# A change to a kernel

A Trainium2 kernel in raw Bass. Each change is traced through the code before it is run; then its result is given, and at the end why.

## The inputs

The reference program's inputs, by name, type and shape:

~~~text
L0_attn_x: float32 [8, 512, 128]
L0_attn_Wq: float32 [128, 1024]
L0_attn_Wk: float32 [128, 1024]
L0_attn_Wv: float32 [128, 1024]
L0_attn_pre_proj: float32 [16, 16]
L0_attn_post_proj: float32 [16, 16]
L0_attn_mem_k: float32 [16, 16, 64]
L0_attn_mem_v: float32 [16, 16, 64]
L0_attn_Wo: float32 [1024, 128]
L0_attn_bo: float32 [128]
L0_ffn_W1: float32 [8, 128, 256]
L0_ffn_b1: float32 [8, 256]
L0_ffn_W3: float32 [8, 128, 256]
L0_ffn_b3: float32 [8, 256]
L0_ffn_W2: float32 [8, 256, 128]
L0_ffn_b2: float32 [8, 128]
L0_ffn_Wg: float32 [128, 8]
L0_ffn_bg: float32 [8]
L0_ffn_Wf: float32 [128, 128]
L0_ffn_bf: float32 [128]
L1_attn_norm_w: float32 [128]
L1_attn_norm_b: float32 [128]
L1_attn_qkv_w: float32 [384, 128]
L1_attn_qkv_b: float32 [384]
L1_attn_proj_w: float32 [128, 128]
L1_attn_proj_b: float32 [128]
L1_ffn_Wr: float32 [128, 8]
L1_ffn_W1: float32 [8, 128, 512]
L1_ffn_b1: float32 [8, 512]
L1_ffn_W2: float32 [8, 512, 128]
L1_ffn_b2: float32 [8, 128]
~~~

## The kernel

This version passes the check below. Parts that the changes do not touch are left out, as marked.

~~~python
import itertools
from contextlib import ExitStack
import numpy as np
import concourse.bass as bass
from concourse import mybir
F32 = mybir.dt.float32
F32R = mybir.dt.float32r
U32 = mybir.dt.uint32
BF16 = mybir.dt.bfloat16
ALU = mybir.AluOpType
ACT = mybir.ActivationFunctionType
AX = mybir.AxisListType
P = 128
B, T, C = 8, 512, 128
NT = T // P
H, DH, NM = 16, 64, 16
HC = H * DH // P
NIT = H // 2
E0, HID0 = 8, 256
E1, HID1 = 8, 512
HM1 = HID1 // P
CAP = int(T / E1 * 1.25)
ROWS_E = B * CAP
NS = ROWS_E // P
HALF = ROWS_E // 2
SLOTS = E1 * ROWS_E
THROWN = 8192.0
PICKS = 2 * NT
EPS = 1e-5
MASKED = -3.3895313892515355e38
KEYS = NM + T
UNITS = 2 * NT
BLOCKS = B * NT
# ... lines 34 to 38 left out
KEEP_AT = (0, 144, 416, 816, 1344)
TURN_AT = (0, 128, 384, 768, 1280)
PARTS = ((0, 0), (0, 1), (1, 0))
assert C == P and NS * P == ROWS_E and E1 == B and TILES0 % NT == 0
class Signal:
    def __init__(self, sem, per_row, preset=0):
        self.sem, self.per_row, self.preset = sem, per_row, preset
    def at(self, b, n):
        return b * self.per_row + (n + self.preset)
def build(nc, x, Wq, Wk, Wv, pre, post, mem_k, mem_v, Wo, bo, W1, b1, W3, b3, W2, b2, Wg, bg, Wf, bf,
          norm_w, norm_b, qkv_w, qkv_b, proj_w, proj_b, Wr, V1, c1, V2, c2, out, x0_slots, y0_slots, x_slots, y_slots):
    with ExitStack() as ctx:
        def sb(name, shape, dt=F32):
            return ctx.enter_context(nc.sbuf_tensor(name, shape, dt))
        def ps(name, shape):
            return ctx.enter_context(nc.psum_tensor(name, shape, F32))
        def sem(name):
            return ctx.enter_context(nc.semaphore(name))
# ... lines 57 to 79 left out
        before = sb("before", [P, P], BF16)
# ... lines 81 to 102 left out
        def v1_hl(e, w):
            return w13_hl[:, (e + 4) % E1, w, :]
# ... lines 105 to 157 left out
        def flat(a):
            return a[:, :, :].rearrange("p a n -> p (a n)")
# ... lines 160 to 243 left out
        def sig(name, per_row, preset=0):
            return Signal(sem(name), per_row, preset)
        def sig0(name, preset=0):
            return Signal(sem(name), 0, preset)
# ... lines 248 to 357 left out
        def bank(i):
            return sc[:, i, :]
        mbs = [mb[:, :], bank(4)]
        def score_slot(u):
            t = u % NT
            n = NM + P * (t + 1)
            if n > 512:
                return sc[:, 0:2, :].rearrange("p a n -> p (a n)")[:, 512 - NM - 256:512 - NM - 256 + n], n
            return bank(2 + t)[:, 0:n], n
        def keep_slot(a, u):
            return a[:, KEEP_AT[u % NT]:KEEP_AT[u % NT + 1]]
        def turn_slot(a, u):
            return a[:, TURN_AT[u % NT]:TURN_AT[u % NT + 1]]
        def entry(name, it):
            if name == "keys0":
                return 4 * it + 1 if it == 0 else 4 * it
            if name == "values1":
                return 4 * it + 5 if it < NIT - 1 else 4 * it + 4
            return 4 * it + {"keys1": 2, "values0": 3}[name]
        def misc_done(b, it, name):
            return misc_ready.sem, misc_ready.at(b, entry(name, it))
        def misc_left(b, it, name):
            return misc_free.sem, misc_free.at(b, entry(name, it))
        SCATTER_AT = ((6, 2), (6, 3), (6, 5), (6, 6), (6, 7), (7, 0), (7, 2), (7, 3))
        G_COPIED, R_COPIED, SU_COPIES, SU_BIASES = 2, 3, 9, 10
        N_M, N_N, N_S, N_V, N_B = 4, 14, 15, 2, 4
        @block.sync
        def _(sp):
            def row(a):
                return a.rearrange("(a n) -> a n", a=1)
            def column(a):
                return a.rearrange("(p a) -> p a", a=1)
            def heads_by_half(a, half):
                return a.rearrange("(c two) k -> two c k", two=2)[half:half + 1].to_broadcast([DH, HC, H])
# ... lines 392 to 441 left out
            def store_y0(q):
                sp.wait_ge(y0_ready, q + 1)
                sp.dma_start(y0_slots[q * T:(q + 1) * T].rearrange("(s p) c -> p s c", p=P),
                             y0_sb[q % 2].rearrange("p (s c) -> p s c", c=C)).then_inc(y0_stored[q % 2], 16)
# ... lines 446 to 454 left out
            def keep_xn1(b):
                sp.wait_ge(xn1_ready.sem, xn1_ready.at(b - 1, 1))
                sp.dma_start(xn_all[:, bass.ds(b - 1, 1), :].rearrange("p o n -> p (o n)"), flat(xn1)
                             ).then_inc(xn1_kept.sem, 16)
            def next_xn(b):
                sp.wait_ge(xnT_ps.sem, xnT_ps.at(b, 1))
                sp.dma_start(flat(xn), xn_all[:, bass.ds(b + 1, 1), :].rearrange("p o n -> p (o n)")
                             ).then_inc(xn_loaded.sem, 16)
# ... lines 463 to 475 left out
            def store_y(e):
                sp.wait_ge(y_ready.sem, e + 1)
                sp.dma_start(y_slots[e * ROWS_E:(e + 1) * ROWS_E].rearrange("(s p) c -> p s c", p=P), y_sb[e % 2]
                             ).then_inc(y_stored[e % 2], 16)
# ... lines 480 to 497 left out
        def _(pool):
# ... lines 499 to 551 left out
            def y0_bias(q):
                pool.wait_ge(y0_copied, q + 1)
                for j in range(NT):
                    e = pool.value_load(tile_e[0:1, NT * q + j:NT * q + j + 1], min_val=0, max_val=E0 - 1)
                    y = y0_sb[q % 2][:, j * C:(j + 1) * C]
                    ins = pool.tensor_tensor(y, y, b2f_b[:, bass.ds(e, 1), :].rearrange("p o c -> p (o c)"), ALU.add)
                ins.then_inc(y0_ready, 1)
# ... lines 559 to 570 left out
            def split(dst, src):
                n = next(casts)
                pool.tensor_copy(dst[0], src).then_inc(cast_done, 1)
                pool.wait_ge(cast_done, n)
                return pool.tensor_tensor(dst[1], src, dst[0], ALU.subtract)
            def split_m(it, k):
                split([mt_hl[:, it, k, w, :] for w in range(2)], mt_all[:, it, k, :]).then_inc(mt_split, 1)
            def split_v1(e):
                split([v1_hl(e, w) for w in range(2)], v1[e]).then_inc(v1_split.sem, 1)
            def next_g(it, k):
                pool.tensor_copy(k_hl[:, :, k, 0:NM], g_hl[:, it % NIT, k, :, :]).then_inc(g_ready[k].sem, 1)
# ... lines 582 to 595 left out
                def each(a):
                    return a.unsqueeze(1).to_broadcast([P, 2, NT, E1])
                def as_picks(i):
                    return picked[:, i, :, :].rearrange("p (k t) e -> p k t e", k=2)
# ... lines 600 to 633 left out
            def scatter(n):
                pool.indirect_dma_start(
                    out=x_slots, out_offset=bass.IndirectOffsetOnAxis(ap=put_at[:, n:n + 1], axis=0),
                    in_=xn1[:, n % NT, :], in_offset=None, bounds_check=SLOTS - 1, oob_is_err=False
                    ).then_inc(scattered.sem, 16)
            def root(b):
                pool.wait_ge(var_ready.sem, var_ready.at(b - 1, 1))
                pool.tensor_tensor(rstd[:, 0:NT], veps[:, 0:NT], neghalf[:, 0:NT], ALU.pow).then_inc(rstd_ready.sem, 1)
            def normalise(b, n, u):
# ... lines 643 to 653 left out
                pool.tensor_scalar(attn_mem[:, t, 2 * (it % NIT) + head // NT, :], src[:, 0:NM],
                                   rden[:, t:t + 1], 1.0, ALU.mult, ALU.mult).then_inc(mem_kept.sem, 1)
            def row(b, tail, last=False):
                def norm(it, u):
                    v = it * UNITS + u
                    normalise(b, v + 1, v)
                def gather0(n):
                    pool.indirect_dma_start(
                        out=y0_pick[:, n // NT, n % NT, :], out_offset=None, in_=y0_slots,
                        in_offset=bass.IndirectOffsetOnAxis(ap=put0[:, n:n + 1], axis=0)).then_inc(y0_taken.sem, 16)
                routing = picks(b) if tail else None
                for it in range(NIT):
                    for u in range(UNITS):
                        if it or u or tail:
                            norm(it, u - 1)
                        if not tail and it + 1 < NIT and u in (2, 5):
                            split_m(it + 1, int(u == 5))
                        if last and 1 <= it <= 4 and u == 5:
                            if it == 1:
                                pool.wait_ge(v_in, 16 * (2 * E1 + 1))
                            split_v1(it - 1)
                        if u == 0:
                            pool.wait_ge(sc_ready.sem, sc_ready.at(b, it * UNITS))
                            pool.nop(nofuse=True)
                            next_g(it, 1)
                        if u == 4:
                            pool.wait_ge(sc_ready.sem, sc_ready.at(b, it * UNITS + 4))
                            pool.nop(nofuse=True)
                            next_g(it + 1, 0)
                        if it == 0 and u == 7:
                            if tail:
                                pool.wait_ge(z0_ready.sem, z0_ready.at(b - 1, 1))
                            pool.nop(nofuse=True)
                            pool.tensor_copy(put0[:, :], take0[:, bass.ds(b, 1), :].rearrange("p o n -> p (o n)"))
                            pool.drain()
                        if 1 <= it <= 4 and u in (3, 6):
                            gather0(2 * (it - 1) + (u == 6))
                        if tail and it == 1 and u == 2:
                            root(b)
                        if tail and (it, u) in ((5, 5), (5, 6), (5, 7), (6, 0), (6, 1)):
                            next(routing)
                        if tail and (it, u) in SCATTER_AT:
                            scatter(SCATTER_AT.index((it, u)))
            row(0, False)
# ... lines 698 to 724 left out
        def _(act):
            def copied(dst, src, stage, scale=1.0):
                act.wait_ge(su_pe, stage)
                act.activation(dst, src, ACT.Copy, scale=scale).then_inc(su_act, 1)
            def folds(first, dst):
                with act.Fori(0, 2) as i:
                    for j in range(2):
                        act.wait_ge(chunk_read.sem, (2 * HC) * i + ((first + j + 2) * HC))
                        act.activation(dst[:, bass.ds(4 * i + 2 * j, 2), :, :].rearrange("p a k c -> p (a k c)"),
                                       bank(j), ACT.Copy).then_inc(fold_copied.sem, 1)
# ... lines 735 to 752 left out
            copied(g_all[:, :, :, :].rearrange("p a k m -> p (a k m)"), bank(3)[:, 0:H * NM], G_COPIED)
            folds(4, n_all)
            copied(r_all[:, :, :].rearrange("p a c -> p (a c)"), bank(2)[:, 0:2 * C], R_COPIED)
            act.wait_ge(routed0, 1)
            for q, src in enumerate((mb[:, :], bank(4), bank(0), bank(1))):
                copied(w2f[:, 2 * q:2 * q + 2, :, :].rearrange("p e m c -> p (e m c)"), src, 4 + q, scale=0.5)
            for q, src in enumerate((bank(3), sa[:, :])):
                copied(b2f_b[:, 4 * q:4 * q + 4, :].rearrange("p e c -> p (e c)"), src, 8 + q)
            def high0(q):
                act.wait_ge(xg0_turned, q + 1)
                if q >= 2:
                    act.wait_ge(up0_ps, 2 * (q - 1))
                act.activation(x0T_hl[q % 2][0], tr[:, :], ACT.Copy).then_inc(x0T_high, 1)
            def tanh0(d):
                act.wait_ge(hu0_ready, d + 1)
                if d >= 2:
                    act.wait_ge(hh0T_ps, d - 1)
                act.activation(hh0[d % 2], hu0[d % 2], ACT.Tanh, scale=0.5).then_inc(th0_ready, 1)
            def turned0(d):
                act.wait_ge(hh0T_ps, d + 1)
                if d >= 2:
                    act.wait_ge(y0_ps, d - 1)
                act.activation(hh0T[d % 2], sa[:, :], ACT.Copy).then_inc(hh0T_ready, 1)
            def y0_out(q):
                act.wait_ge(y0_ps, 2 * q + 2)
                if q >= 2:
                    act.wait_ge(y0_stored[q % 2], 16 * (q // 2))
                act.activation(y0_sb[q % 2], mbs[q % 2], ACT.Copy).then_inc(y0_copied, 1)
            high0(0)
            for d in range(DUOS0 + 3):
                if d % 2 == 0 and d // 2 + 1 < GROUPS0:
                    high0(d // 2 + 1)
                if 1 <= d <= DUOS0:
                    tanh0(d - 1)
                if 2 <= d < DUOS0 + 2:
                    turned0(d - 2)
                if d >= 4 and d % 2 == 0:
                    y0_out(d // 2 - 2)
            def evacuate(b, it, name, dst):
                act.wait_ge(*misc_done(b, it, name))
                return act.activation(dst, mb[:, :], ACT.Copy)
            def x_turned(b):
                act.wait_ge(xnT_ps.sem, xnT_ps.at(b, 1))
                act.activation(xnT[:, :], mb[:, :], ACT.Copy).then_inc(xnT_ready.sem, 1)
            def x_highs(b):
                act.wait_ge(xnT_ready.sem, xnT_ready.at(b, 1))
                act.wait_ge(sc_ready.sem, sc_ready.at(b, 0))
                act.activation(x_hl[:, 0, :], xnT[:, :], ACT.Copy).then_inc(x_high.sem, 1)
            def keys(b, it, k):
                evacuate(b, it, f"keys{k}", k_hl[:, 0, k, NM:KEYS]).then_inc(key_high.sem, 1)
            def exps(b, n, u):
                t = u % NT
                src, w = score_slot(u)
                act.wait_ge(nmax_ready.sem, nmax_ready.at(b, n))
                act.activation(keep_slot(ex, u), src, ACT.Exp, bias=nmax[:, t:t + 1]).then_inc(exp_done.sem, 1)
            def turned(b, n, u):
                t = u % NT
                act.wait_ge(tr_ready.sem, tr_ready.at(b, n))
                act.wait_ge(av_done.sem, av_done.at(b, n - 4))
                act.activation(turn_slot(attnT, u), tr[:, 0:P * (t + 1)], ACT.Copy).then_inc(attnT_ready.sem, 1)
            def mem_turned(b, g):
                act.wait_ge(memT_ps.sem, memT_ps.at(b, g + 1))
                act.activation(memT[:, :], mb[:, :], ACT.Copy).then_inc(memT_ready.sem, 1)
            def row_tail(b):
                act.wait_ge(z0_ready.sem, z0_ready.at(b - 1, 1))
                act.activation(sg[:, :, :], facc[:, :, :], ACT.Tanh, scale=0.5).then_inc(gate_tanh.sem, 1)
                yield
                mem_turned(b - 1, 1)
                yield
                act.wait_ge(xn1T_ps.sem, xn1T_ps.at(b - 1, 1))
                act.activation(xn1T[:, :], mb[:, :], ACT.Copy).then_inc(xn1T_ready.sem, 1)
                yield
                act.wait_ge(logit_ready.sem, logit_ready.at(b - 1, 1))
                act.activation(pr1[:, :, :], lg1[:, :, :], ACT.Exp).then_inc(gexp_done.sem, 1)
                yield
                act.wait_ge(pos_ps.sem, pos_ps.at(b - 1, 1))
                act.activation(pos[:, :, :].rearrange("p t e -> p (t e)"), mb[:, 0:NT * E1], ACT.Copy
                               ).then_inc(pos_ready.sem, 1)
                yield
            ACT_TAIL = {(0, 1): 1, (0, 2): 1, (2, 2): 1, (3, 6): 1, (5, 2): 1}
            def row(b, tail, last=False):
                rest = row_tail(b) if tail else None
                if tail:
                    turned(b, -2, -3)
                keys(b, 0, 0)
                if tail:
                    turned(b, -1, -2)
                for it in range(NIT):
                    for u in range(UNITS):
                        v = it * UNITS + u
                        if it == NIT - 1 and u == 7 and not last:
                            x_highs(b + 1)
                        exps(b, v + 1, v)
                        if it == 0 and u < 3:
                            if u == 0 and tail:
                                turned(b, 0, -1)
                        else:
                            turned(b, v - 2, v - 3)
                        if u == 0:
                            keys(b, it, 1)
                        if u == 1 or u == 6:
                            k = int(u == 6)
                            act.wait_ge(av_done.sem, av_done.at(b, it * UNITS + (k - 1) * NT))
                            evacuate(b, it, f"values{k}", wv[:, :, k, :]).then_inc(misc_free.sem, 1)
                            if it == NIT - 1 and u == 6 and not last:
                                x_turned(b + 1)
                        if u == 4 and it + 1 < NIT:
                            keys(b, it + 1, 0)
                        if it == 4 and u == 3:
                            mem_turned(b, 0)
                        if tail:
                            for _ in range(ACT_TAIL.get((it, u), 0)):
                                next(rest)
            x_turned(0)
            x_highs(0)
            row(0, False)
            with act.Fori(1, B - 1) as b:
                row(b, True)
            row(B - 1, True, last=True)
            for u in (-3, -2, -1):
                turned(B, u + 1, u)
            for _ in row_tail(B):
                pass
            def high(e):
                act.wait_ge(xg_turned.sem, e + 1)
                if e >= 2:
                    act.wait_ge(up_ps.sem, HM1 * (e - 1))
                act.activation(xT_hl[e % 2][0][:, 0:T], tr[:, :], ACT.Copy)
                act.activation(xT_hl[e % 2][0][:, T:ROWS_E], sa[:, 0:P], ACT.Copy).then_inc(xT_ready.sem, 1)
            def relu(e, m):
                act.wait_ge(up_ps.sem, HM1 * e + m + 1)
                if e >= 2:
                    act.wait_ge(down_ps.sem, e - 1)
                act.activation(hid[e % 2][m].rearrange("p (h n) -> p h n", h=2), sc[:, 2 * (m % 2):2 * (m % 2) + 2, 0:HALF],
                               ACT.Relu, bias=c1c[:, e, m:m + 1]).then_inc(up_act.sem, 1)
            high(0)
            for e in range(E1):
                relu(e, 0)
                if e + 1 < E1:
                    high(e + 1)
                relu(e, 2)
            def hnorm(r):
                act.wait_ge(hn_ready.sem, r + 1)
                act.wait_ge(hT_ps.sem, r + 1)
                act.activation(hnT[r % 2], bank(0), ACT.Copy).then_inc(hT_ready.sem, 1)
            hnorm(0)
            for r in range(B + 1):
                if r < B:
                    act.wait_ge(v_ps.sem, r + 1)
                    act.activation(vT[r % 2], bank(1), ACT.Identity, bias=v_bias[:, 0:1]).then_inc(vT_ready.sem, 1)
                    act.wait_ge(cmax_ready.sem, r + 1)
                    act.activation(cw[:, r % 2, :], tr[:, 0:C], ACT.Exp, bias=cmax[:, r % 2:r % 2 + 1], scale=float(1.0 / np.sqrt(T))
                                   ).then_inc(cexp_done.sem, 1)
                    if r + 1 < B:
                        hnorm(r + 1)
                if r:
                    act.wait_ge(z_ready.sem, r)
                    act.activation(zg, z, ACT.Tanh, scale=0.5).then_inc(z_tanh.sem, 1)
                if r < B:
                    act.wait_ge(cwT_ps.sem, r + 1)
                    act.activation(cwT[:, r % 2, :], sa[:, 0:C], ACT.Copy).then_inc(cwT_ready.sem, 1)
                    act.wait_ge(aT_ps.sem, r + 1)
                    act.activation(aT[r % 2], bank(2), ACT.Copy).then_inc(aT_ready.sem, 1)
        @block.vector
        def _(dve):
            for s in (chunk_read, fold_copied):
                dve.memset(den[:, 0:1], 0.0).then_inc(s.sem, s.preset)
                dve.drain()
            for i in range(2):
                blocks = range(16 * i, 16 * i + 16)
                half = slice(16 * i, 16 * i + 16)
                dve.wait_ge(x_in[i], 16)
                for t in blocks:
                    dve.bn_stats(stats[:, t, :], xn_all[:, t // NT, (t % NT) * C:(t % NT + 1) * C])
                dve.drain()
                for t in blocks:
                    dve.bn_aggr(mv[:, t, :], stats[:, t, :])
                dve.drain()
                dve.tensor_scalar(veps[:, half], mv[:, half, 1], EPS, None, ALU.add).then_inc(var0_ready, 1)
            for t in range(BLOCKS):
                if t % 16 == 0:
                    dve.wait_ge(rstd0_ready, t // 16 + 1)
                xb = xn_all[:, t // NT, (t % NT) * C:(t % NT + 1) * C]
                ins = dve.tensor_scalar(xb, xb, mv[:, t, 0:1], rstd[:, t:t + 1], ALU.subtract, ALU.mult)
                if t % NT == NT - 1:
                    ins.then_inc(xn0_ready, 1)
            def top2(pr, lg, rank, red_, a, b_, ties, n, exps):
                dve.drain()
                dve.tensor_reduce(red_, lg, AX.X, ALU.max)
                dve.drain()
                dve.tensor_tensor(lg, lg, red_.unsqueeze(2).to_broadcast([P, n, E0]), ALU.subtract).then_inc(exps[0], 1)
                dve.wait_ge(exps[1], exps[2])
                dve.tensor_reduce(red_, pr, AX.X, ALU.add)
                dve.drain()
                dve.reciprocal(red_, red_)
                dve.drain()
                dve.tensor_tensor(pr, pr, red_.unsqueeze(2).to_broadcast([P, n, E0]), ALU.mult)
                dve.drain()
                other = pr.unsqueeze(2).to_broadcast([P, n, E0, E0])
                own = pr.unsqueeze(3).to_broadcast([P, n, E0, E0])
                dve.tensor_tensor(a, other, own, ALU.is_gt)
                dve.tensor_tensor(b_, other, own, ALU.is_equal)
                dve.drain()
                dve.tensor_tensor(b_, b_, ties.unsqueeze(1).to_broadcast([P, n, E0, E0]), ALU.mult)
                dve.drain()
                dve.tensor_tensor(a, a, b_, ALU.add)
                dve.drain()
                dve.tensor_reduce(rank, a, AX.X, ALU.add)
                dve.drain()
            dve.wait_ge(loaded_v, 16 * N_V)
            dve.wait_ge(consts, 1)
            for i in range(2):
                half = slice(16 * i, 16 * i + 16)
# ... lines 966 to 971 left out
            def by_block(i, k):
                return ids0[:, i, k * BLOCKS:(k + 1) * BLOCKS]
            def weigh(k):
                if k == 0:
                    dve.tensor_scalar(pk0, rank0, 0.5, None, ALU.is_lt)
                else:
                    dve.tensor_scalar(pk0, rank0, 1.0, None, ALU.is_equal)
                dve.drain()
                dve.tensor_tensor(pm0, pk0, pr0, ALU.mult)
                dve.drain()
                dve.tensor_reduce(by_block(0, k), pm0, AX.X, ALU.add)
                dve.drain()
# ... lines 984 to 1022 left out
            def scale_chunks(first, src, col):
                with dve.Fori(0, 2) as i:
                    for j in range(2):
                        for c in range(HC):
                            dve.wait_ge(chunk_read.sem, (2 * HC) * i + ((first + j) * HC + c + 1))
                            dve.nop(nofuse=True)
                            dve.tensor_tensor(scaled[:, c, :, :], src[:, c, :].unsqueeze(1).to_broadcast([P, 4, C]),
                                              col[:, c, bass.ds(8 * i + 4 * j, 4)].unsqueeze(2).to_broadcast([P, 4, C]),
                                              ALU.mult).then_inc(chunk_ready, 1)
# ... lines 1032 to 1051 left out
            def low0(q):
                dve.wait_ge(x0T_high, q + 1)
                dve.tensor_tensor(x0T_hl[q % 2][1], tr[:, :], x0T_hl[q % 2][0], ALU.subtract).then_inc(x0T_low, 1)
            def hidden0(d):
                dve.wait_ge(up0_ps, d + 1)
                if d >= 2:
                    dve.wait_ge(hu0_ready, d - 1)
                for j in range(2):
                    e = dve.value_load(tile_e[0:1, 2 * d + j:2 * d + j + 1], min_val=0, max_val=E0 - 1)
                    ins = dve.tensor_tensor(hb0[d % 2][:, j, :], bank(2 * (d % 2) + j),
                                            b13_b[:, bass.ds(e, 1), :].rearrange("p o n -> p (o n)"), ALU.add)
                ins.then_inc(hb0_ready, 1)
            def silu0(d):
                dve.wait_ge(th0_ready, d + 1)
                dve.scalar_tensor_tensor(out=hh0[d % 2], in0=hh0[d % 2], scalar=1.0, in1=hu0[d % 2],
                                         op0=ALU.add, op1=ALU.mult).then_inc(hh0_ready, 1)
# ... lines 1068 to 1077 left out
            def x_lows(b):
                dve.wait_ge(x_high.sem, x_high.at(b, 1))
                dve.tensor_tensor(x_hl[:, 1, :], xnT[:, :], x_hl[:, 0, :], ALU.subtract).then_inc(x_low.sem, 1)
            def keys_low(b, it, k):
                dve.wait_ge(key_high.sem, key_high.at(b, 2 * it + k + 1))
                dve.nop(nofuse=True)
                dve.tensor_tensor(k_hl[:, 1, k, NM:KEYS], mb[:, :], k_hl[:, 0, k, NM:KEYS], ALU.subtract
                                  ).then_inc(misc_free.sem, 1)
            def top(b, n, u):
                t = u % NT
                src, w = score_slot(u)
                dve.wait_ge(sc_ready.sem, sc_ready.at(b, n))
                dve.nop(nofuse=True)
                dve.max(top8[:, t, :], src).then_inc(top_done.sem, 1)
                dve.wait_ge(top_done.sem, top_done.at(b, n))
                dve.tensor_scalar(nmax[:, t:t + 1], top8[:, t, 0:1], -1.0, None, ALU.mult
                                  ).then_inc(nmax_ready.sem, 1)
            def keep(b, n, u):
                t = u % NT
                src, w = score_slot(u)
                dve.wait_ge(exp_done.sem, exp_done.at(b, n))
                dve.wait_ge(mem_kept.sem, mem_kept.at(b, n - 4))
                dve.scalar_tensor_tensor(out=keep_slot(kept, u), in0=src, scalar=top8[:, t, 7:8],
                                         in1=keep_slot(ex, u), op0=ALU.is_ge, op1=ALU.mult,
                                         accum_out=den[:, t:t + 1]).then_inc(kept_ready.sem, 1)
                dve.wait_ge(kept_ready.sem, kept_ready.at(b, n))
                dve.reciprocal(rden[:, t:t + 1], den[:, t:t + 1]).then_inc(rden_ready.sem, 1)
            def row_tail(b):
                r = b - 1
                dve.wait_ge(y0_taken.sem, y0_taken.at(r, 16 * PICKS))
                for t in range(NT):
                    dve.scalar_tensor_tensor(out=facc[:, t, :], in0=y0_pick[:, 0, t, :], scalar=p0_pick[:, bass.ds(r, 1), t],
                                             in1=bf_b[:, :], op0=ALU.mult, op1=ALU.add)
                yield
                dve.drain()
                for t in range(NT):
                    ins = dve.scalar_tensor_tensor(out=facc[:, t, :], in0=y0_pick[:, 1, t, :],
                                                   scalar=p0_pick[:, bass.ds(r, 1), NT + t],
                                                   in1=facc[:, t, :], op0=ALU.mult, op1=ALU.add)
                ins.then_inc(z0_ready.sem, 1)
                yield
                dve.wait_ge(gate_tanh.sem, gate_tanh.at(r, 1))
                dve.scalar_tensor_tensor(out=sg[:, :, :], in0=sg[:, :, :], scalar=1.0, in1=facc[:, :, :], op0=ALU.add, op1=ALU.mult)
                yield
                dve.drain()
                dve.wait_ge(s0_ready.sem, s0_ready.at(r, 1))
                dve.scalar_tensor_tensor(out=sg[:, :, :], in0=sg[:, :, :], scalar=0.5,
                                         in1=sa[:, :].rearrange("p (t c) -> p t c", t=NT),
                                         op0=ALU.mult, op1=ALU.mult).then_inc(sa_read.sem, 1)
                yield
                x1 = x1_all[:, bass.ds(r, 1), :].rearrange("p o n -> p (o n)")
                dve.drain()
                dve.tensor_tensor(x1, flat(sg), x1, ALU.add)
                yield
                dve.drain()
                for t in range(NT):
                    dve.bn_stats(stats[:, t, :], x1_all[:, bass.ds(r, 1), t * C:(t + 1) * C].rearrange("p o n -> p (o n)"))
                yield
                dve.drain()
                for t in range(NT):
                    dve.bn_aggr(mv[:, t, :], stats[:, t, :])
                dve.drain()
                dve.tensor_scalar(veps[:, 0:NT], mv[:, 0:NT, 1], EPS, None, ALU.add).then_inc(var_ready.sem, 1)
                yield
                dve.wait_ge(rstd_ready.sem, rstd_ready.at(r, 1))
                for t in range(NT):
                    ins = dve.tensor_scalar(xn1[:, t, :], x1_all[:, bass.ds(r, 1), t * C:(t + 1) * C].rearrange("p o n -> p (o n)"),
                                            mv[:, t, 0:1], rstd[:, t:t + 1], ALU.subtract, ALU.mult)
                ins.then_inc(xn1_ready.sem, 1)
                yield
                dve.wait_ge(logit_ps.sem, logit_ps.at(r, 1))
                dve.tensor_copy(lg1[:, :, :], mb[:, 0:NT * E1].rearrange("p (t e) -> p t e", t=NT)
                                ).then_inc(lg1_read.sem, 1)
                dve.drain()
                dve.tensor_reduce(red[:, 0:NT], lg1[:, :, :], AX.X, ALU.max)
                dve.drain()
                dve.tensor_tensor(lg1[:, :, :], lg1[:, :, :], red[:, 0:NT].unsqueeze(2).to_broadcast([P, NT, E1]),
                                  ALU.subtract).then_inc(logit_ready.sem, 1)
                yield
                dve.wait_ge(gexp_done.sem, gexp_done.at(r, 1))
                dve.tensor_reduce(red[:, 0:NT], pr1[:, :, :], AX.X, ALU.add)
                dve.drain()
                dve.reciprocal(red[:, 0:NT], red[:, 0:NT])
                yield
                dve.drain()
                dve.tensor_tensor(pr1[:, :, :], pr1[:, :, :], red[:, 0:NT].unsqueeze(2).to_broadcast([P, NT, E1]), ALU.mult)
                yield
                dve.drain()
                other = pr1[:, :, :].unsqueeze(2).to_broadcast([P, NT, E1, E1])
                own = pr1[:, :, :].unsqueeze(3).to_broadcast([P, NT, E1, E1])
                dve.tensor_tensor(cmpa[:, :, :, :], other, own, ALU.is_gt)
                dve.tensor_tensor(cmpb[:, :, :, :], other, own, ALU.is_equal)
                yield
                dve.drain()
                dve.tensor_tensor(cmpb[:, :, :, :], cmpb[:, :, :, :],
                                  ties1[:, :, :].unsqueeze(1).to_broadcast([P, NT, E1, E1]), ALU.mult)
                yield
                dve.drain()
                dve.tensor_tensor(cmpa[:, :, :, :], cmpa[:, :, :, :], cmpb[:, :, :, :], ALU.add)
                yield
                dve.drain()
                dve.tensor_reduce(rank1[:, :, :], cmpa[:, :, :, :], AX.X, ALU.add)
                dve.drain()
                dve.tensor_scalar(chosen[:, :, :], rank1[:, :, :], 1.5, None, ALU.is_lt).then_inc(chosen_ready.sem, 1)
                yield
                dve.wait_ge(scattered.sem, scattered.at(r, 16 * PICKS))
                dve.wait_ge(xn1_kept.sem, xn1_kept.at(r, 16))
                yield
            DVE_TAIL = {(0, 0): 1, (0, 1): 1, (0, 2): 1, (0, 3): 1, (0, 5): 1, (0, 7): 1, (1, 0): 1, (1, 3): 1,
                        (3, 3): 1, (3, 7): 1, (4, 0): 1, (4, 1): 1, (4, 2): 1, (4, 4): 1, (4, 6): 1, (7, 7): 1}
            def row(b, tail, last=False):
                rest = row_tail(b) if tail else None
                if tail:
                    keep(b, 0, -1)
                keys_low(b, 0, 0)
                for it in range(NIT):
                    for u in range(UNITS):
                        v = it * UNITS + u
                        top(b, v + 1, v)
                        if it == NIT - 1 and u == 7 and not last:
                            x_lows(b + 1)
                        if v:
                            keep(b, v, v - 1)
                        if u == 1:
                            keys_low(b, it, 1)
                        if u == 5 and it + 1 < NIT:
                            keys_low(b, it + 1, 0)
                        if tail:
                            for _ in range(DVE_TAIL.get((it, u), 0)):
                                next(rest)
            dve.wait_ge(x1_in, 16)
            x_lows(0)
            row(0, False)
            with dve.Fori(1, B - 1) as b:
                row(b, True)
            row(B - 1, True, last=True)
            keep(B, 0, -1)
            for _ in row_tail(B):
                pass
            def stats1(r):
                for t in range(NT):
                    dve.bn_stats(stats[:, (r % 2) * NT + t, :], xn_all[:, r, t * C:(t + 1) * C])
                dve.drain()
                for t in range(NT):
                    dve.bn_aggr(mv1[:, r, t, :], stats[:, (r % 2) * NT + t, :])
                dve.drain()
                dve.tensor_scalar(veps1[:, r, :], mv1[:, r, :, 1], EPS, None, ALU.add).then_inc(var1_ready.sem, 1)
            def low(e):
                dve.wait_ge(xT_ready.sem, e + 1)
                dve.tensor_tensor(xT_hl[e % 2][1][:, 0:T], tr[:, :], xT_hl[e % 2][0][:, 0:T], ALU.subtract)
                dve.tensor_tensor(xT_hl[e % 2][1][:, T:ROWS_E], sa[:, 0:P], xT_hl[e % 2][0][:, T:ROWS_E], ALU.subtract
                                  ).then_inc(xT_low.sem, 1)
            def relu(e, m):
                dve.wait_ge(up_ps.sem, HM1 * e + m + 1)
                if e >= 2:
                    dve.wait_ge(down_ps.sem, e - 1)
                dve.tensor_scalar(hid[e % 2][m].rearrange("p (h n) -> p h n", h=2), sc[:, 2 * (m % 2):2 * (m % 2) + 2, 0:HALF],
                                  c1c[:, e, m:m + 1], 0.0, ALU.add, ALU.max).then_inc(up_dve.sem, 1)
            def y_of(e):
                dve.wait_ge(down_ps.sem, e + 1)
                if e >= 2:
                    dve.wait_ge(y_stored[e % 2], 16 * (e // 2))
                c2_e = c2_b[:, e, :].unsqueeze(1)
                dve.tensor_tensor(y_sb[e % 2][:, 0:NT, :], mbs[0].rearrange("p (s c) -> p s c", c=C),
                                  c2_e.to_broadcast([P, NT, C]), ALU.add)
                dve.tensor_tensor(y_sb[e % 2][:, NT:NS, :], mbs[1][:, 0:C].rearrange("p (s c) -> p s c", c=C),
                                  c2_e.to_broadcast([P, NS - NT, C]), ALU.add).then_inc(y_ready.sem, 1)
            dve.wait_ge(xn1_kept.sem, xn1_kept.at(B, 0))
            dve.wait_ge(v_in, 16 * (2 * E1 + 1))
            stats1(0)
            low(0)
            for e in range(E1):
                relu(e, 1)
                if e:
                    y_of(e - 1)
                if e + 1 < E1:
                    low(e + 1)
                    stats1(e + 1)
                relu(e, 3)
            def hnorm(r):
                dve.wait_ge(rstd1_ready.sem, r + 1)
                if r >= 2:
                    dve.wait_ge(hT_ps.sem, r - 1)
                for t in range(NT):
                    ins = dve.tensor_scalar(hn[r % 2][:, t, :], xn_all[:, r, t * C:(t + 1) * C], mv1[:, r, t, 0:1],
                                            rstd1[:, r, t:t + 1], ALU.subtract, ALU.mult)
                ins.then_inc(hn_ready.sem, 1)
            hnorm(0)
            y_of(E1 - 1)
            for r in range(B + 1):
                last = r - 1
                if r < B:
                    dve.wait_ge(qk_ps.sem, r + 1)
                    for j in range(2):
                        ins = dve.tensor_tensor(
                            qk[r % 2][:, 2 * j:2 * j + 2, :, :].rearrange("p t a c -> p t (a c)"),
                            mbs[j].rearrange("p (t n) -> p t n", t=2),
                            qk_bias[:, :, :].rearrange("p a c -> p (a c)").unsqueeze(1).to_broadcast([P, 2, 2 * C]), ALU.add)
                    ins.then_inc(qk_ready.sem, 1)
                if r:
                    dve.wait_ge(proj_ps.sem, r)
                    dve.tensor_tensor(s1[last % 2], bank(3), s1[last % 2], ALU.add).then_inc(s1_ready.sem, 1)
                if r < B:
                    dve.wait_ge(cw_ps.sem, r + 1)
                    dve.tensor_reduce(cmax[:, r % 2:r % 2 + 1], tr[:, 0:C], AX.X, ALU.max)
                    dve.drain()
                    dve.tensor_scalar(cmax[:, r % 2:r % 2 + 1], cmax[:, r % 2:r % 2 + 1], float(-1.0 / np.sqrt(T)), None, ALU.mult
                                      ).then_inc(cmax_ready.sem, 1)
                    dve.tensor_tensor(s1[r % 2].rearrange("p (t c) -> p t c", t=NT), xn_all[:, r, :].rearrange("p (t c) -> p t c", t=NT),
                                      pb_b[:, :].unsqueeze(1).to_broadcast([P, NT, C]), ALU.add)
# ... lines 1288 to 1317 left out
        def _(pe):
            def folds(first, lhsT):
                with pe.Fori(0, 2) as i:
                    for j in range(2):
                        pe.wait_ge(fold_copied.sem, 2 * i + (first + j + 1))
                        for c in range(HC):
                            pe.wait_ge(chunk_ready, (2 * HC) * i + ((first + j) * HC + c + 1))
                            ins = pe.matmul(bank(j), lhsT[:, c, :], scaled[:, c, :, :].rearrange("p k n -> p (k n)"),
                                            start=(c == 0), stop=(c == HC - 1))
                            ins.then_inc(chunk_read.sem, 1)
            def turn(dst, src):
                for t in range(NT):
                    ins = pe.transpose(dst[:, t * P:(t + 1) * P], src[:, t * C:(t + 1) * C], ident[:, :])
                return ins
# ... lines 1332 to 1396 left out
            def turned0(q):
                pe.wait_ge(xg0_loaded[q % 2], 16 * (q // 2 + 1))
                if q:
                    pe.wait_ge(x0T_low, q)
                turn(tr, xg0[q % 2].rearrange("p s c -> p (s c)")).then_inc(xg0_turned, 1)
# ... lines 1402 to 1416 left out
            def hh_turned0(d):
                pe.wait_ge(hh0_ready, d + 1)
                if d:
                    pe.wait_ge(hh0T_ready, d)
                turn(sa, hh0[d % 2]).then_inc(hh0T_ps, 1)
# ... lines 1422 to 1462 left out
            def turned(b, n, u):
                t = u % NT
                pe.wait_ge(attn_ready.sem, attn_ready.at(b, n))
                pe.wait_ge(attnT_ready.sem, attnT_ready.at(b, n - 1))
                src = turn_slot(attn, u)
                for j in range(t + 1):
                    ins = pe.transpose(tr[:, j * P:(j + 1) * P], src[:, j * P:(j + 1) * P], ident[:, :])
                ins.then_inc(tr_ready.sem, 1)
            def attend(b, n, u):
                t = u % NT
                k = u % UNITS // NT
                pe.wait_ge(attnT_ready.sem, attnT_ready.at(b, n))
                src = turn_slot(attnT, u)
                for j in range(t + 1):
                    ins = pe.matmul(sa[:, t * C:(t + 1) * C], src[:, j * P:(j + 1) * P], wv[:, j, k, :],
                                    start=False, stop=False, skip_group_check=True)
                ins.then_inc(av_done.sem, 1)
            def misc(b, it, name, guard, pieces):
                pe.wait_ge(*guard)
                for at, width, lhsT, rhs, start, stop in pieces:
                    ins = pe.matmul(mb[:, at:at + width], lhsT, rhs, start=start, stop=stop)
                ins.then_inc(misc_ready.sem, 1)
                return misc_left(b, it, name)
            def keys(b, it, k, guard, first):
                if first:
                    pe.wait_ge(mt_split, 2 * it + k + 1)
                return misc(b, it, f"keys{k}", guard, [(0, T, mt_hl[:, it, k, w, :], x_hl[:, m, :], i == 0, i == 2)
                                                       for i, (w, m) in enumerate(PARTS)])
            def values(b, it, k, guard):
                return misc(b, it, f"values{k}", guard, [(t * C, C, xnT[:, t * P:(t + 1) * P], n_all[:, it, k, :], True, True)
                                                         for t in range(NT)])
            def x_turned(b, guard):
                if guard is not None:
                    pe.wait_ge(*guard)
                pe.wait_ge(xn_loaded.sem, xn_loaded.at(b, 16))
                pe.nop(nofuse=True)
                turn(mb, flat(xn)).then_inc(xnT_ps.sem, 1)
            def mem_turned(b, g, guard):
                pe.wait_ge(*guard)
                pe.wait_ge(mem_kept.sem, mem_kept.at(b, NIT * UNITS * (g + 1) // 2))
                for t in range(NT):
                    ins = pe.transpose(mb[:, t * P:(t + 1) * P],
                                       attn_mem[:, t, 8 * g:8 * g + 8, :].rearrange("p h m -> p (h m)"), ident[:, :])
                ins.then_inc(memT_ps.sem, 1)
                return memT_ready.sem, memT_ready.at(b, g + 1)
            def mem_attend(b, g):
                pe.wait_ge(memT_ready.sem, memT_ready.at(b, g + 1))
                for t in range(NT):
                    ins = pe.matmul(sa[:, t * C:(t + 1) * C], memT[:, t * P:(t + 1) * P], r_all[:, g, :],
                                    start=False, stop=(g == 1), skip_group_check=True)
                return ins
            def xn1_turned(b, guard):
                pe.wait_ge(*guard)
                pe.wait_ge(xn1_ready.sem, xn1_ready.at(b - 1, 1))
                pe.nop(nofuse=True)
                turn(mb, flat(xn1)).then_inc(xn1T_ps.sem, 1)
                return xn1T_ready.sem, xn1T_ready.at(b - 1, 1)
            def logits(b, guard):
                pe.wait_ge(*guard)
                pe.wait_ge(xn1T_ready.sem, xn1T_ready.at(b - 1, 1))
                for t in range(NT):
                    ins = pe.matmul(mb[:, t * E1:(t + 1) * E1], xn1T[:, t * P:(t + 1) * P], wr[:, :], start=True, stop=True)
                ins.then_inc(logit_ps.sem, 1)
                return lg1_read.sem, lg1_read.at(b - 1, 1)
            def positions(b, guard):
                pe.wait_ge(*guard)
                pe.wait_ge(chosen_ready.sem, chosen_ready.at(b - 1, 1))
                for t in range(NT):
                    for s in range(t + 1):
                        ins = pe.matmul(mb[:, t * E1:(t + 1) * E1], before[:, :] if s == t else ones_h[:, :],
                                        chosen[:, s, :], start=(s == 0), stop=(s == t))
                ins.then_inc(pos_ps.sem, 1)
                return pos_ready.sem, pos_ready.at(b - 1, 1)
            def row(b, tail, last=False):
                guard = (xnT_ready.sem, xnT_ready.at(b, 1))
                if tail:
                    turned(b, -2, -3)
                    attend(b, -3, -4)
                pe.wait_ge(x_low.sem, x_low.at(b, 1))
                guard = keys(b, 0, 0, guard, not tail)
                if tail:
                    turned(b, -1, -2)
                    attend(b, -2, -3)
                for it in range(NIT):
                    for u in range(UNITS):
                        v = it * UNITS + u
                        if u == 6:
                            guard = values(b, it, 1, guard)
                        if it == NIT - 1 and u == 7 and not last:
                            x_turned(b + 1, guard)
                        if tail and (it, u) == (2, 2):
                            guard = xn1_turned(b, guard)
                        if tail and (it, u) == (3, 2):
                            guard = logits(b, guard)
                        if tail and (it, u) == (5, 2):
                            guard = positions(b, guard)
                        if u == 3:
                            if it == 0 and tail:
                                mem_attend(b - 1, 1).then_inc(s0_ready.sem, 1)
                            if it == 4:
                                guard = mem_turned(b, 0, guard)
                        scores(b, v + 1, v)
                        if it == 0 and u < 3:
                            if tail:
                                if u == 0:
                                    turned(b, 0, -1)
                                    attend(b, -1, -2)
                                if u == 1:
                                    attend(b, 0, -1)
                                if u == 2:
                                    guard = mem_turned(b - 1, 1, guard)
                        else:
                            turned(b, v - 2, v - 3)
                            if v >= 4:
                                attend(b, v - 3, v - 4)
                        if it == 0 and u == 3:
                            if tail:
                                pe.wait_ge(sa_read.sem, sa_read.at(b - 1, 1))
                                pe.nop(nofuse=True)
                            pe.matmul(sa[:, :], ones_row[:, :], bo_row[:, :, :].to_broadcast([1, NT, C]),
                                      start=True, stop=False, skip_group_check=True)
                        if u == 0:
                            guard = keys(b, it, 1, guard, not tail)
                        if u == 1:
                            guard = values(b, it, 0, guard)
                        if u == 4 and it + 1 < NIT:
                            guard = keys(b, it + 1, 0, guard, not tail)
                        if it == 4 and u == 7:
                            mem_attend(b, 0)
            pe.wait_ge(y0_copied, GROUPS0)
            pe.wait_ge(hh0T_ready, DUOS0)
            x_turned(0, None)
            row(0, False)
            with pe.Fori(1, B - 1) as b:
                row(b, True)
            row(B - 1, True, last=True)
            for u in (-3, -2, -1):
                turned(B, u + 1, u)
                attend(B, u, u - 1)
            attend(B, 0, -1)
            guard = mem_turned(B - 1, 1, misc_left(B - 1, NIT - 1, "values1"))
            mem_attend(B - 1, 1).then_inc(s0_ready.sem, 1)
            guard = positions(B, logits(B, xn1_turned(B, guard)))
            def turned_in(e):
                pe.wait_ge(xg_loaded[e % 2], 16 * (e // 2 + 1))
                if e:
                    pe.wait_ge(xT_low.sem, e)
                for s in range(NS):
                    dst = tr[:, s * P:(s + 1) * P] if s < NT else sa[:, 0:P]
                    ins = pe.transpose(dst, xg[e % 2][:, s, :], ident[:, :])
                ins.then_inc(xg_turned.sem, 1)
            def up(e, m):
                if m == 0:
                    pe.wait_ge(xT_low.sem, e + 1)
                    pe.wait_ge(v1_split.sem, e + 1)
                if e or m >= 2:
                    n = 2 * e + m // 2
                    pe.wait_ge(*((up_dve.sem, n) if m % 2 else (up_act.sem, n)))
                for half in range(2):
                    for i, (w, x_) in enumerate(PARTS):
                        ins = pe.matmul(bank(2 * (m % 2) + half)[:, 0:HALF], v1_hl(e, w)[:, m * P:(m + 1) * P],
                                        xT_hl[e % 2][x_][:, half * HALF:(half + 1) * HALF], start=(i == 0), stop=(i == 2))
                ins.then_inc(up_ps.sem, 1)
            def down(e, which):
                for s in which:
                    if s == 0:
                        pe.wait_ge(up_act.sem, 2 * e + 2)
                        pe.wait_ge(up_dve.sem, 2 * e + 2)
                        if e == 0:
                            pe.wait_ge(v_in, 16 * (2 * E1 + 1))
                        if e:
                            pe.wait_ge(y_ready.sem, e)
                    dst = mbs[0][:, s * C:(s + 1) * C] if s < NT else mbs[1][:, 0:C]
                    for m in range(HM1):
                        ins = pe.matmul(dst, hid[e % 2][m][:, s * P:(s + 1) * P], v2[:, e, m, :],
                                        start=(m == 0), stop=(m == HM1 - 1))
                    if s == NS - 1:
                        ins.then_inc(down_ps.sem, 1)
            pe.wait_ge(*guard)
            turned_in(0)
            for e in range(E1):
                up(e, 0)
                up(e, 1)
                if e + 1 < E1:
                    turned_in(e + 1)
                if e:
                    down(e - 1, (0, 1))
                up(e, 2)
                if e:
                    down(e - 1, (2, 3))
                up(e, 3)
                if e:
                    down(e - 1, (4,))
            down(E1 - 1, range(NS))
            def hn_turned(r):
                pe.wait_ge(hn_ready.sem, r + 1)
                if r:
                    pe.wait_ge(hT_ready.sem, r)
                turn(bank(0), flat(hn[r % 2])).then_inc(hT_ps.sem, 1)
            pe.wait_ge(up_act.sem, 2 * E1)
            pe.wait_ge(up_dve.sem, 2 * E1)
            hn_turned(0)
            for r in range(B + 1):
                if r < B:
                    pe.wait_ge(hT_ready.sem, r + 1)
                    pe.wait_ge(*((qk_ready.sem, r) if r else (y_ready.sem, E1)))
                    for t in range(NT):
                        ins = pe.matmul(mbs[t // 2][:, (t % 2) * 2 * C:(t % 2 + 1) * 2 * C], hnT[r % 2][:, t * P:(t + 1) * P],
                                        qkvT[:, 0:2, :].rearrange("p a c -> p (a c)"), start=True, stop=True)
                    ins.then_inc(qk_ps.sem, 1)
                    if r:
                        pe.wait_ge(vT_ready.sem, r)
                    pe.matmul(bank(1), qkvT[:, 2, :], hnT[r % 2], start=True, stop=True).then_inc(v_ps.sem, 1)
                if r:
                    pe.wait_ge(aT_ready.sem, r)
                    if r >= 2:
                        pe.wait_ge(s1_ready.sem, r - 1)
                    for t in range(NT):
                        ins = pe.matmul(bank(3)[:, t * C:(t + 1) * C], aT[(r - 1) % 2][:, t * P:(t + 1) * P], projT[:, :],
                                        start=True, stop=True)
                    ins.then_inc(proj_ps.sem, 1)
                if r < B:
                    pe.wait_ge(qk_ready.sem, r + 1)
                    if r:
# ... lines 1687 to 1701 left out
_INS = ["L0_attn_x", "L0_attn_Wq", "L0_attn_Wk", "L0_attn_Wv", "L0_attn_pre_proj", "L0_attn_post_proj",
# ... lines 1703 to 1706 left out
_BY_CHUNK = ("L1_ffn_b1",)
_ROWS_OF_HEADS = ("L0_attn_Wq", "L0_attn_Wk", "L0_attn_Wv")
_MEMORY = ("L0_attn_mem_k", "L0_attn_mem_v")
_TURNED = ("L0_attn_post_proj", "L0_ffn_b2", "L1_attn_qkv_w", "L1_attn_proj_w")
def kernel(**inputs):
# ... lines 1712 to 1715 left out
    for name in _INS:
# ... lines 1717 to 1729 left out
        args.append(nc.dram_tensor(name, a.shape, mybir.dt.from_np(a.dtype), kind="ExternalInput").ap())
    args.append(nc.dram_tensor("out", (B, T, C), F32, kind="ExternalOutput").ap())
    for name, n in (("x0_slots", SLOTS0), ("y0_slots", SLOTS0), ("x_slots", SLOTS), ("y_slots", SLOTS)):
        args.append(nc.dram_tensor(name, (n, C), F32, kind="Internal").ap())
# ... lines 1734 to 1737 left out
~~~

## The check

Each version is built for the chip and then run in the instruction-level simulator with its race detector on. The run must end, and the outputs must be finite and agree with the reference within bounds. A version can fail by a data race, a semaphore race, a deadlock, NaN or inf, wrong values, a read of memory that it has not written, or a refusal by the build. The simulator fills memory that was never written with NaN and refuses most reads of bytes that still belong to an earlier tile.

## Change 1, to the kernel above

~~~diff
--- before.py
+++ after.py
@@ -850,7 +850,10 @@
                             turned(b, v - 2, v - 3)
                         if u == 0:
                             keys(b, it, 1)
-                        if u == 1 or u == 6:
+                        if tail:
+                            for _ in range(ACT_TAIL.get((it, u), 0)):
+                                next(rest)
+                        if u == 2 or u == 6:
                             k = int(u == 6)
                             act.wait_ge(av_done.sem, av_done.at(b, it * UNITS + (k - 1) * NT))
                             evacuate(b, it, f"values{k}", wv[:, :, k, :]).then_inc(misc_free.sem, 1)
@@ -860,9 +863,6 @@
                             keys(b, it + 1, 0)
                         if it == 4 and u == 3:
                             mem_turned(b, 0)
-                        if tail:
-                            for _ in range(ACT_TAIL.get((it, u), 0)):
-                                next(rest)
             x_turned(0)
             x_highs(0)
             row(0, False)
@@ -1583,7 +1583,7 @@
                                       start=True, stop=False, skip_group_check=True)
                         if u == 0:
                             guard = keys(b, it, 1, guard, not tail)
-                        if u == 1:
+                        if u == 2:
                             guard = values(b, it, 0, guard)
                         if u == 4 and it + 1 < NIT:
                             guard = keys(b, it + 1, 0, guard, not tail)
~~~

### Trace

1. The hunks, in order.
 - ACT `row`: the `ACT_TAIL` block now runs before the `values` evacuation.
 - The same ACT hunk moves the `values0` evacuation (reads `mb`, writes `wv[:, :, 0, :]`, increments `misc_free`) from u == 1 to u == 2.
 - ACT second hunk: the old `ACT_TAIL` place, at the end of the unit, is removed.
 - PE `row`: `values(b, it, 0, guard)` (waits its guard, writes `mb`, increments `misc_ready`) moves from u == 1 to u == 2, still after `scores(b, v + 1, v)`.

2. Do the `misc_ready` counts still fit? `entry` gives keys0 of it 0 → 1, keys1 → 2, values0 → 3, keys0 of it 1 → 4, values1 of it 0 → 5, keys1 of it 1 → 6. PE issues keys1 at u=0, values0 at u=2, keys0 of the next trip at u=4 and values1 at u=6. The last trip gives 30, 31, 32. The order of these calls is unchanged, so the counts hold.

3. Is `wv` half 0 rewritten too early or too late? At it=3, ACT waits `av_done.at(b, 20)`. PE attends n = v-3, so by v=26 it has reached n=23, and the old readers are done. The first new reader is attend n=25, which needs `attnT_ready` 25. ACT posts that from `turned(b, 25, 24)` at v=27, after the evacuation at v=26 on a queue that is strict FIFO. This closes.

4. Units with another user of `mb` at u=2, tail rows (b ≥ 1). At (0,2) PE runs `mem_turned(b - 1, 1, guard)` and then `values0`, guarded by `memT_ready`. ACT at (0,2) runs the second tail step, `mem_turned`, before the `values0` evacuation. The orders agree; without the moved tail block ACT would have waited on entry 3 first.

5. At (2,2) PE runs `xn1_turned`, then `scores(b, 19, 18)`, then `values0`, guarded by `xn1T_ready`. ACT's third tail step copies `xn1T` before its `values0` wait, and its earlier `exps(b, 19, 18)` needs scores 19, already issued by PE. This closes. At (5,2), `positions` is released by ACT's fifth step `pos_ready`, also placed first, and `chosen` comes from DVE at (4,6). This closes too.

6. At (3,2) PE runs `guard = logits(b, guard)`, which returns `lg1_read.sem, lg1_read.at(b - 1, 1)`. This guard is released by DVE, not ACT, so moving the ACT tail block does not help here. PE then runs `scores(b, 27, 26)`, `turned(b, 24, 23)`, `attend(b, 23, 22)` and `values(b, 3, 0, guard)`, whose `misc` begins with `pe.wait_ge(*guard)`. Can DVE post `lg1_read` before PE goes further?

7. Counting the yields of DVE's `row_tail` against `DVE_TAIL`: (0,0), (0,1), (0,2), (0,3), (0,5), (0,7), (1,0), (1,3) take steps one to eight, the eighth making `xn1`. Step nine is `dve.wait_ge(logit_ps.sem, ...)`, `tensor_copy(lg1 ...)` and `.then_inc(lg1_read.sem, 1)`. It falls at (3,3).

8. In DVE's unit (3,3), v = 27, the tail step comes last. The unit opens with `top(b, 28, 27)`, which does `dve.wait_ge(sc_ready.sem, sc_ready.at(b, 28))`. The body of `scores` is partly left out, but `top` reads the slot of unit 27 after this wait, and PE fills it with `scores(b, 28, 27)` in its own unit (3,3). PE's instruction stream reaches that only after the `lg1_read` wait at (3,2). The Trainium skill's TensorE page gives matmuls program order, with only weight loads pulled ahead, so scores 28 cannot pass the wait.

9. Could something else release either side? The only printed increment of `lg1_read` is that `tensor_copy`. Earlier the next guarded `misc` after `logits` was `keys(b, 4, 0, ...)` at (3,4), after scores 28, so the handshake had a free unit. Now PE waits for DVE and DVE for PE. ACT joins them, waiting for `misc_ready` entry 15 at (3,2).

10. Row 0 has `tail` false and never calls `logits`, so it goes through. The first row of the `Fori`, b = 1, stops at it 3, u 2 on every schedule. No new operand, shape or bank is introduced, and no earlier race or wrong value was found; `mb` stays guarded along one chain. The forecast is a circular wait between PE and DVE over `lg1_read` and `sc_ready`.

Verdict before the run: it deadlocks (chance of passing: 3 in 100).

### Result

The version deadlocked.

~~~text
DeadlockException: Deadlock detected!
simulate(): machine quiescent with 37 timeline(s) still parked — deadlock:
  core 0 I-16168: parked on SemWait { wait: SyncWait { sync_type: semaphore, id: 191, ant_name: Some("lg1_read"), wait_mode: sem_ge_reg, wait_value: None, wait_reg: Some("PE_PE___fori_15575_i_snap_15578") }, receive_overhead_ns: 29 }
  core 0 I-18863: parked on SemWait { wait: SyncWait { sync_type: semaphore, id: 172, ant_name: Some("xnT_ps"), wait_mode: sem_ge_reg, wait_value: None, wait_reg: Some("SP_tmp_215") }, receive_overhead_ns: 0 }
  core 0 I-2686: parked on SemWait { wait: SyncWait { sync_type: semaphore, id: 166, ant_name: Some("rden_ready"), wait_mode: sem_ge_reg, wait_value: None, wait_reg: Some("Pool_tmp_2682") }, receive_overhead_ns: 8 }
  core 0 I-4922: parked on SemWait { wait: SyncWait { sync_type: semaphore, id: 159, ant_name: Some("misc_ready"), wait_mode: sem_ge_reg, wait_value: None, wait_reg: Some("Activation_tmp_4919") }, receive_overhead_ns: 8 }
[cut]
~~~

## Trying a fix

Steps 6 to 9 found it: I-16168 is PE parked on `lg1_read` (id 191), I-4922 Activation on `misc_ready` (id 159); the DVE entry is cut. `DVE_TAIL` must release `lg1_read` before `top(b, 28, 27)`. Unit (3,2) does; `values0` keeps its new place. No other guard repeats this.

~~~diff
--- before.py
+++ after.py
@@ -1185,5 +1185,5 @@
                 yield
             DVE_TAIL = {(0, 0): 1, (0, 1): 1, (0, 2): 1, (0, 3): 1, (0, 5): 1, (0, 7): 1, (1, 0): 1, (1, 3): 1,
-                        (3, 3): 1, (3, 7): 1, (4, 0): 1, (4, 1): 1, (4, 2): 1, (4, 4): 1, (4, 6): 1, (7, 7): 1}
+                        (3, 2): 1, (3, 7): 1, (4, 0): 1, (4, 1): 1, (4, 2): 1, (4, 4): 1, (4, 6): 1, (7, 7): 1}
             def row(b, tail, last=False):
                 rest = row_tail(b) if tail else None
~~~

PE posts `logit_ps` and scores 27 before its `lg1_read` wait. DVE's (3,2) needs only those, then releases `values0` before asking for scores 28. The sixteen tail steps keep their order and number, and `gexp_done` is still awaited at (3,7). The `misc_free` chain stays serial through the other u == 2 users. A hidden cycle through the left-out body of `scores` remains possible, but is unlikely. Chance of passing: 91 in 100.

The patched version passed the check.

The run confirms that the check passes with the ninth tail step at (3, 2); nothing ran on a chip. The patch cures the fault and keeps the whole change; DVE now waits for `logit_ps` one unit earlier. Moving PE's `logits` to (3, 3) is an untried alternative. The forecast's "needs only those" is false: `keep(b, 26, 25)` there also waits on `exp_done` and `mem_kept`.

## Why change 1 failed

Each engine meets its waits in the order of its own stream. A wait can end only if the engine that releases it needs, up to its releasing step, nothing that stands behind that wait, directly or through another engine.

Before the change `values0` ran at (3, 1), ahead of `logits`. The next use of the guard was `keys(b, 4, 0, ...)` at (3, 4), after the scores that DVE needed.

The Trainium skill's page on hangs lists unsatisfiable semaphore waits as a cause, so a chip would hang too (not run).

The trace in hindsight. Steps 6 to 9 decided it, and they hold: the `lg1_read` guard, the ninth tail step at (3, 3), and scores 28 behind PE's wait. Step 8 calls the body of `scores` partly left out, but none of it is printed; the step used only its place in PE's order and `top`'s wait. That `scores` is what posts `sc_ready` is therefore inferred from its call and from the waits on its result. The patched version keeps the moved `values0` and tail block of steps 3 to 5 and passes, so they need not be undone. The printed message names neither the row nor the unit, so b = 1 and (3, 2) rest on the code.

To carry over. When a guarded PE step moves past another step that returns the guard, find the engine that releases that guard and check that, in its own order up to the release, it needs nothing PE issues after the new wait, directly or through another engine.
